# A change to a kernel

A Trainium2 kernel in raw Bass. Each change is traced through the code before it is run; then its result is given, and at the end why.

## The inputs

From the reference program:

~~~python
kernel_name = 'mk_perceiver_d1_seqx_r4_c2b384'
~~~

The reference program's inputs, by name, type and shape:

~~~text
x: float32 [32, 32, 256]
ctx_1024: float32 [32, 257, 256]
L0_xattn_Wq: float32 [256, 256]
L0_xattn_bq: float32 [256]
L0_xattn_Wk: float32 [256, 256]
L0_xattn_bk: float32 [256]
L0_xattn_Wv: float32 [256, 256]
L0_xattn_bv: float32 [256]
L0_attn_Wq: float32 [256, 1024]
L0_attn_Wk: float32 [256, 1024]
L0_attn_Wv: float32 [256, 1024]
L0_attn_Wo: float32 [1024, 256]
L0_attn_W_feat: float32 [64, 128]
L0_ffn_w1: float32 [1024, 256]
L0_ffn_w2: float32 [256, 1024]
~~~

## The kernel

This version passes the check below. Parts that the changes do not touch are left out, as marked.

~~~python
from contextlib import ExitStack
import concourse.bass as bass
import numpy as np
from concourse import mybir
F32 = mybir.dt.float32
F32R = mybir.dt.float32r
BF16 = mybir.dt.bfloat16
ALU = mybir.AluOpType
ACT = mybir.ActivationFunctionType
AX = mybir.AxisListType
P = 128
B, T, D = 32, 32, 256
L = 257
NG = B * T // P
BG = P // T
PT = 2 * T
DC = D // P
H, HD, NF = 16, 64, 128
E = H * HD
HALF_E = E // 2
PAIRS = H // 2
STEPS = 2 * PAIRS
HALF = NG // 2
TOK = HALF * P
VW = HD + 1
HID = 4 * D
HC = HID // P
LN_EPS, DEN_EPS, Q_EPS = 1e-5, 1e-6, 1e-5
# ... lines 29 to 35 stand in the diff
        def bank(name, shape, dt=F32):
            return stack.enter_context(nc.psum_tensor(name, shape, dt))
        base = (nc.sbuf_base + 63) // 64 * 64
        size = {F32: 4, F32R: 4, BF16: 2}
# ... lines 40 to 42 left out
            def take(self, name, shape, dt=F32):
                t = nc.alloc_sbuf_tensor_at(name, shape, dt, offset=self.at)
                self.at += (int(np.prod(shape[1:])) * size[dt] + 31) // 32 * 32
                return t
        keep = Region(base)
        res = keep.take("res", [P, NG, D])
        nT_hi = keep.take("nT_hi", [P, DC, NG * P], F32R)
        nT_lo = keep.take("nT_lo", [P, DC, NG * P], F32R)
        wp_raw = keep.take("wp_raw", [P, 2, DC, P])
        w1q = keep.take("w1q", [P, DC, HID], BF16)
        w2q = keep.take("w2q", [P, HC, D], BF16)
        ident = keep.take("ident", [P, P])
        identb = keep.take("identb", [P, P], BF16)
# ... lines 56 to 60 left out
        ones = keep.take("ones", [P, P])
        wp_hi = keep.take("wp_hi", [P, 2, DC, P], F32R)
        wp_lo = keep.take("wp_lo", [P, 2, DC, P], F32R)
        mh = keep.take("mh", [P, NG])
        lnm = keep.take("lnm", [P, 3, NG, 2])
        lnv = keep.take("lnv", [P, 3, NG])
        lnr = keep.take("lnr", [P, 3, NG])
        lns = keep.take("lns", [P, 3, NG, 6])
        sm = keep.take("sm", [P, 8, NG])
        wsum = keep.take("wsum", [P, 8])
# ... lines 71 to 73 left out
        bqk = keep.take("bqk", [P, 4, DC])
# ... lines 75 to 79 left out
        wv_hi = keep_v.take("wv_hi", [P, DC, E], F32R)
        wv_lo = keep_v.take("wv_lo", [P, DC, E], F32R)
# ... lines 82 to 90 left out
        z2 = Region(work_at)
        x_hi = [[z2.take(f"x_hi{h}{t}", [P, TOK], F32R) for t in range(2)] for h in range(2)]
        x_lo = [[z2.take(f"x_lo{h}{t}", [P, TOK], F32R) for t in range(2)] for h in range(2)]
        sq_hi = [[z2.take(f"sq_hi{h}{t}", [P, TOK], F32R) for t in range(2)] for h in range(2)]
        sq_lo = [[z2.take(f"sq_lo{h}{t}", [P, TOK], F32R) for t in range(2)] for h in range(2)]
        sq = [[z2.take(f"sq{h}{t}", [P, TOK]) for t in range(2)] for h in range(2)]
        w1_raw = z2.take("w1_raw", [P, DC, HID])
        w2_raw = z2.take("w2_raw", [P, HC, D])
        smk = [z2.take(f"smk{h}", [P, 2 * HALF, PT]) for h in range(2)]
        z = Region(work_at)
        wv_raw = z.take("wv_raw", [P, DC, E])
        xwq = z.take("xwq", [P, DC, D])
        xwk = z.take("xwk", [P, DC, D])
        xwv = z.take("xwv", [P, DC, D])
# ... lines 105 to 112 stand in the diff
        xT_lo = z.take("xT_lo", [P, DC, TOK], F32R)
        qkT = [z.take(f"qkT{i}", [P, DC, TOK]) for i in range(2)]
# ... lines 115 to 125 stand in the diff
        xr3 = z3.take("xr3", [P, D])
        aq = z3.take("aq", [P, D], BF16)
# ... lines 128 to 134 left out
        assert top <= nc.sbuf_usable_end, (top, nc.sbuf_usable_end)
        b0, b1, b2, b3 = (bank(f"b{i}", [P, 512]) for i in range(4))
# ... lines 137 to 155 stand in the diff
        ln_var = [sem(f"ln_var{i}") for i in range(3)]
        ln_rstd = [sem(f"ln_rstd{i}") for i in range(3)]
        ln_out = [sem(f"ln_out{i}") for i in range(3)]
        t_sum = sem("t_sum")
        xT_mm, xT_h, xT_l = sem("xT_mm"), sem("xT_h"), sem("xT_l")
        qk_mm, qk_cp = sem("qk_mm"), sem("qk_cp")
        sc_mm, sc_bias, sc_exp = sem("sc_mm"), sem("sc_bias"), sem("sc_exp")
        pT_mm, pT_cp = sem("pT_mm"), sem("pT_cp")
        av_mm, av_cp, avT_mm, avT_h, avT_l = (sem(n) for n in ("av_mm", "av_cp", "avT_mm", "avT_h", "avT_l"))
        wv_mm, x1_cp = sem("wv_mm"), sem("x1_cp")
        nT_mm, nT_h, nT_l = sem("nT_mm"), sem("nT_h"), sem("nT_l")
        v_mm, v_cp = sem("v_mm"), sem("v_cp")
        w_split = sem("w_split")
        a_mm = sem("a_mm")
        x_h, x_l = sem("x_h"), sem("x_l")
        sq_f, sq_h, sq_l = sem("sq_f"), sem("sq_h"), sem("sq_l")
# ... lines 172 to 181 left out
        def _(sp):
            def load_ctx(g):
                if g >= CB:
                    sp.wait_ge(sc_mm, g - CB + 1)
                sp.dma_start(cT[g % CB][:], ctxT[:, BG * g:BG * (g + 1), :].rearrange(
                    "(c p) b k -> p c b k", p=P)).then_inc(ld_cT[g % CB], 16)
                if g >= CB:
                    sp.wait_ge(av_mm, g - CB + 1)
                sp.dma_start(cn[g % CB][:], ctx[BG * g:BG * (g + 1), 0:2 * P, :].rearrange(
                    "b (p c) d -> p b c d", c=2)).then_inc(ld_cn[g % CB], 16)
            def load_pair(p):
# ... lines 193 to 218 stand in the diff
                load_ctx(g)
            sp.wait_ge(av_cp, NG)
            sp.dma_start(w1_raw[:], w1T.rearrange("(c p) n -> p c n", p=P)).then_inc(ld_w1, 16)
            sp.dma_start(w2_raw[:], w2T.rearrange("(c p) n -> p c n", p=P)).then_inc(ld_w2, 16)
            sp.dma_start(wo[:], aWo.rearrange("(c p) n -> p c n", p=P)).then_inc(ld_wo, 16)
# ... lines 224 to 227 left out
            for g in range(NG):
                sp.wait_ge(fin_r, g + 1)
                sp.dma_start(outv[g], fin[g % 2][:]).then_inc(stored[g % 2], 16)
            for s in stored:
                sp.wait_ge(s, 16 * NG // 2)
        @block.gpsimd
# ... lines 234 to 264 stand in the diff
                pool.wait_ge(ld_qk, p * 32 + 32)
                ones_c = ones[:].rearrange("p (c n) -> p c n", c=1).broadcast_to([P, DC, P])
                for t in range(2):
                    nc.gpsimd.tensor_tensor(wp_hi[:, t], wp_raw[:, t], ones_c, ALU.mult).then_inc(w_split, 1)
                for t in range(2):
                    pool.wait_ge(w_split, p * 4 + 1 + t)
# ... lines 271 to 282 stand in the diff
                    pool.wait_ge(sq_f, 2 * s + t + 1)
                    pool.wait_ge(sq_h, 2 * s + t + 1)
# ... lines 285 to 317 left out
                    round_a(i)
        @block.scalar
# ... lines 320 to 338 stand in the diff
                    act.wait_ge(pT_mm, g - 1)
                    act.wait_ge(av_cp, g - 1)
                nc.scalar.activation(prob[g % 2][:, 0:L], b1[:, 0:L], ACT.Exp, bias=sm[:, 2, g:g + 1],
                                     accum_out=sm[:, 3, g:g + 1]).then_inc(sc_exp, 1)
            def pTc(g):
                act.wait_ge(pT_mm, g + 1)
                if g >= 1:
                    act.wait_ge(av_mm, g)
                copy(pT[:], b3[:, 0:2 * P]).then_inc(pT_cp, 1)
            def avT(g):
# ... lines 349 to 358 stand in the diff
                    act.wait_ge(setup_pool, 2)
                copy(va[:, g, hh * 8:hh * 8 + 8, 0:HD], (b2[:], b6)[hh].rearrange("p (h d) -> p h d", d=HD)
                     ).then_inc(v_cp, 1)
            def weight_sum(n, raw, junk_out, load):
                act.wait_ge(load, 16)
                nc.scalar.activation(junk_out, raw, ACT.Abs, accum_out=wsum[:, n:n + 1]).then_inc(w_sum, 1)
            def squares(s):
                for t in range(2):
                    act.wait_ge(a_mm, s * 2 + 1 + t)
# ... lines 368 to 405 stand in the diff
                for t in range(2):
                    for a in range(2):
                        act.wait_ge(f_mm, 4 * s + 2 * t + a + 1)
                        nc.scalar.activation(phi[s % 2][t][a][:], (b2, b3)[a][:], ACT.Exp).then_inc(f_exp, 1)
            for i in range(1, STEPS + 1):
# ... lines 411 to 416 stand in the diff
                    act.wait_ge(o_mm, g - 1)
                copy(yT[g % 2][:, 0:4, :], b0[:]).then_inc(yT_a, 1)
# ... lines 419 to 461 left out
        def _(dve):
            count = [0]
            def link(ins):
                count[0] += 1
                ins.then_inc(dve_step, 1)
                dve.wait_ge(dve_step, count[0])
# ... lines 468 to 472 left out
            def stats(n, g0, g1):
                for g in range(g0, g1):
                    mark(nc.vector.bn_stats(lns[:, n, g, :], res[:, g, :]))
                settle()
                for g in range(g0, g1):
                    mark(nc.vector.bn_aggr(lnm[:, n, g, :], lns[:, n, g, :]))
                settle()
# ... lines 480 to 540 stand in the diff
                link(nc.vector.tensor_reduce(sm[:, 0, g:g + 1], b1[:, 0:L], AX.X, ALU.max))
                link(nc.vector.tensor_tensor(sm[:, 1, g:g + 1], sm[:, 0, g:g + 1], sm[:, 5, g:g + 1], ALU.add))
                nc.vector.tensor_tensor(sm[:, 2, g:g + 1], sm[:, 5, g:g + 1], sm[:, 1, g:g + 1],
                                        ALU.subtract).then_inc(sc_bias, 1)
            def avc(g):
                dve.wait_ge(av_mm, g + 1)
                if g >= 1:
                    dve.wait_ge(avT_mm, g)
                if g == 0:
                    dve.wait_ge(ld_cl, 16 * BG)
                nc.vector.scalar_tensor_tensor(out=av[:], in0=cl[:, g, :], scalar=prob[g % 2][:, L - 1:L],
# ... lines 552 to 567 stand in the diff
                mark(nc.vector.reciprocal(sm[:, 4, g:g + 1], sm[:, 3, g:g + 1]))
            def weight_scales():
                dve.wait_ge(w_bc, 1)
# ... lines 571 to 573 left out
                for at, half in ((4, 0.5), (6, -0.5)):
                    nc.vector.tensor_scalar(wsum[:, at:at + 2], wsum[:, 2:4], half, None, ALU.mult).then_inc(w_half, 1)
            def copies(s):
                for t in range(2):
# ... lines 578 to 616 stand in the diff
                    dve.wait_ge(n_mm, s - 1)
                nc.vector.tensor_tensor(
                    smk[s % 2][:], b45[:, s % 2, :].rearrange("p (g n) -> p g n", n=PT),
                    mask[:].rearrange("p (a n) -> p a n", a=1).broadcast_to([P, 2 * HALF, PT]),
                    ALU.mult).then_inc(s_mask, 1)
            def outputs(s):
# ... lines 623 to 630 left out
                for a in range(2):
                    nc.vector.tensor_tensor(
                        y[:, HALF * h:HALF * (h + 1), pair * P + a * HD:pair * P + (a + 1) * HD], acc[:, a, :, 0:HD],
                        rden[:, h, HALF * a:HALF * (a + 1)].rearrange("p (g o) -> p g o", o=1).broadcast_to([P, HALF, HD]),
                        ALU.mult).then_inc(n_y, 1)
# ... lines 636 to 642 stand in the diff
                if i >= 3:
                    outputs(i - 3)
# ... lines 645 to 697 left out
        def _(pe):
            def three(acc, l_hi, l_lo, r_hi, r_lo, first, last):
# ... lines 700 to 745 stand in the diff
                for c in range(DC):
                    for b in range(BG):
                        at = (g % HALF) * P + T * b
                        mm = pe.matmul(b1[T * b:T * (b + 1), 0:L], qkT[g // HALF][:, c, at:at + T],
                                       cT[g % CB][:, c, b, :], start=(c == 0), stop=(c == DC - 1))
                mm.then_inc(sc_mm, 1)
            def pTt(g):
                pe.wait_ge(sc_exp, g + 1)
                if g >= 1:
                    pe.wait_ge(pT_cp, g)
                for c in range(2):
                    mm = pe.transpose(b3[:, c * P:(c + 1) * P], prob[g % 2][:, c:2 * P:2], ident[:])
                mm.then_inc(pT_mm, 1)
            def avm(g):
                pe.wait_ge(pT_cp, g + 1)
                pe.wait_ge(ld_cn[g % CB], 16 * (g // CB + 1))
                if g >= 1:
                    pe.wait_ge(av_cp, g)
                for c in range(2):
                    for b in range(BG):
                        mm = pe.matmul(b4[T * b:T * (b + 1), 0:D], pT[:, c, T * b:T * (b + 1)],
                                       cn[g % CB][:, b, c, :], start=(c == 0), stop=(c == 1))
# ... lines 768 to 784 stand in the diff
                    mm = three(b0[:, 0:D], avT_hi[:, c, :], avT_lo[:, c, :], xwv_hi[:, c, :], xwv_lo[:, c, :],
                               c == 0, c == DC - 1)
                mm.then_inc(wv_mm, 1)
            def nT(g):
                pe.wait_ge(ln_out[1], g + 1)
# ... lines 790 to 802 stand in the diff
                    mm = three((b2[:], b6)[hh], nT_hi[:, c, g * P:(g + 1) * P], nT_lo[:, c, g * P:(g + 1) * P],
# ... lines 804 to 845 stand in the diff
                pe.wait_ge(sq_l, 2 * s + t + 1)
                terms = ((feat_hi, x_hi[h][t]), (feat_lo, x_hi[h][t]), (feat_hi, x_lo[h][t]),
                         (neg_half, sq_hi[h][t]), (neg_half, sq_lo[h][t]))
                for n, (w, v) in enumerate(terms):
                    for a in range(2):
                        if n == 0 and 4 * s + 2 * t + a >= 2:
                            pe.wait_ge(f_exp, 4 * s + 2 * t + a - 1)
                        rows = slice(HD * a, HD * (a + 1))
# ... lines 854 to 856 left out
            def attention(s):
# ... lines 858 to 861 left out
                for a in range(2):
                    for g in range(HALF):
                        for b in range(P // PT):
                            at = slice(g * P + b * PT, g * P + (b + 1) * PT)
# ... lines 866 to 868 left out
            def numerators(s):
# ... lines 870 to 873 left out
                for g in range(HALF):
                    for b, a in ((0, 0), (1, 1), (0, 1), (1, 0)):
                        keys = slice(PT * b, PT * (b + 1))
# ... lines 877 to 887 stand in the diff
            for i in range(2, STEPS):
                if i % 2 == 0:
                    pe.wait_ge(w_split, 2 * i + 4)
# ... lines 891 to 896 stand in the diff
                attention(i - 2)
# ... lines 898 to 973 left out
def kernel(**inputs):
# ... lines 975 to 977 left out
    ctx = a["ctx_1024"]
    rows = np.arange(P)
    key, query = rows[:, None] % PT, np.arange(PT)[None, :]
    causal = (key <= query) & (key // T == query // T)
    data = {
        "x": a["x"].reshape(B * T, D), "ctx": ctx, "ctxT": ctx.transpose(2, 0, 1),
        "xWq": a["L0_xattn_Wq"], "bq": a["L0_xattn_bq"].reshape(DC, P).T, "xWk": a["L0_xattn_Wk"], "bk": a["L0_xattn_bk"].reshape(DC, P).T,
        "xWvT": a["L0_xattn_Wv"].T, "bv": a["L0_xattn_bv"],
        "aWq": a["L0_attn_Wq"], "aWk": a["L0_attn_Wk"], "aWv": a["L0_attn_Wv"], "aWo": a["L0_attn_Wo"],
# ... lines 987 to 992 stand in the diff
    for name, v in data.items():
        v = np.ascontiguousarray(v)
# ... lines 995 to 1000 left out
~~~

## The check

Each version is built for the chip and then run in the instruction-level simulator with its race detector on. The run must end, and the outputs must be finite and agree with the reference within bounds. A version can fail by a data race, a semaphore race, a deadlock, NaN or inf, wrong values, a read of memory that it has not written, or a refusal by the build. The simulator fills memory that was never written with NaN and refuses most reads of bytes that still belong to an earlier tile.

## Change 1, to the kernel above

~~~diff
--- before.py
+++ after.py
@@ -29,7 +29,7 @@
 ROUND = 12582912.0
 CB = 3
 def build(nc, x, ctx, ctxT, xWq, bq, xWk, bk, xWvT, bv, aWq, aWk, aWv, aWo, Wf, w1T, w2T,
-          ident_d, mask_d, out):
+          ident_d, mask_d, seq_d, out):
     with ExitStack() as stack:
         def sem(name):
             return stack.enter_context(nc.semaphore(name))
@@ -105,8 +105,6 @@
         bvb = z.take("bvb", [P, D])
         m_hi = z.take("m_hi", [P, DC, D], F32R)
         m_lo = z.take("m_lo", [P, DC, D], F32R)
-        xwv_hi = z.take("xwv_hi", [P, DC, D], F32R)
-        xwv_lo = z.take("xwv_lo", [P, DC, D], F32R)
         v1b = z.take("v1b", [P, D + 2])
         xn = z.take("xn", [P, HALF, D])
         xT_hi = z.take("xT_hi", [P, DC, TOK], F32R)
@@ -115,11 +113,14 @@
         prob = [z.take(f"prob{i}", [P, L + 3]) for i in range(2)]
         pT = z.take("pT", [P, 2, P])
         cl = z.take("cl", [P, NG, D])
+        z.at = max(z.at, z2.at - 2 * size[F32] * 2 * HALF * PT)
+        xn2 = [z.take(f"xn2_{i}", [P, D]) for i in range(2)]
         z.at = max(z.at, z2.at)
+        xwv_hi = z.take("xwv_hi", [P, DC, D], F32R)
+        xwv_lo = z.take("xwv_lo", [P, DC, D], F32R)
         av = z.take("av", [P, D])
         avT_hi = z.take("avT_hi", [P, DC, P], F32R)
         avT_lo = z.take("avT_lo", [P, DC, P], F32R)
-        xn2 = [z.take(f"xn2_{i}", [P, D]) for i in range(2)]
         z3 = Region(work_at)
         yT = [z3.take(f"yT{i}", [P, HC, P]) for i in range(2)]
         xn3 = z3.take("xn3", [P, D])
@@ -137,19 +138,23 @@
         b45 = bank("b45", [P, 2, 512])
         b67 = bank("b67", [P, 2, 512])
         b4, b5, b6, b7 = b45[:, 0, :], b45[:, 1, :], b67[:, 0, :], b67[:, 1, :]
-        def xT_bank(g):
-            return b7 if g in (1, 3) else b6
-        def qk_bank(h, c):
-            return ((b0, b2), (b2, b6))[h][c][:, :]
-        ld_x = [sem(f"ld_x{i}") for i in range(2)]
-        ld_c, ld_small, ld_wv, ld_xwv, ld_w1, ld_w2, ld_qk, ld_wo, ld_cl = (
-            sem(n) for n in ("ld_consts", "ld_small", "ld_wv", "ld_xwv", "ld_w1", "ld_w2",
+        def qk_bank(j, m):
+            return (b7, b6)[m][:, 0:D] if j < 2 else b7[:, m * D:(m + 1) * D]
+        def proj_bank(s, t):
+            return (b5, b7)[t] if s == 0 else (b0, b1)[t][:]
+        ld_x = [sem(f"ld_x{i}") for i in range(3)]
+        ld_m, ld_bq, ld_bk, ld_ident, ld_bv = (sem(n) for n in ("ld_m", "ld_bq", "ld_bk", "ld_ident", "ld_bv"))
+        ld_c, ld_wv, ld_xwv, ld_w1, ld_w2, ld_qk, ld_wo, ld_cl = (
+            sem(n) for n in ("ld_consts", "ld_wv", "ld_xwv", "ld_w1", "ld_w2",
                              "ld_qk", "ld_wo", "ld_cl"))
         ld_cT = [sem(f"ld_cT{i}") for i in range(CB)]
         ld_cn = [sem(f"ld_cn{i}") for i in range(CB)]
         stored = [sem(f"stored{i}") for i in range(2)]
         dve_step = sem("dve_step")
-        setup_mm, setup_cp, setup_pool, setup_dve = (sem(n) for n in ("setup_mm", "setup_cp", "setup_pool", "setup_dve"))
+        setup_pool, setup_dve = sem("setup_pool"), sem("setup_dve")
+        m_mm, m_h, m_l = sem("m_mm"), sem("m_h"), sem("m_l")
+        u_mm, u_cp, v1_mm, v1_cp, id_cp = (sem(n) for n in ("u_mm", "u_cp", "v1_mm", "v1_cp", "id_cp"))
+        res_b = sem("res_b")
         wv_h, wv_l = sem("wv_h"), sem("wv_l")
         split1, w_sum, w_bc, w_scale, w_half, w_low, w_quant = (
             sem(n) for n in ("split1", "w_sum", "w_bc", "w_scale", "w_half", "w_low", "w_quant"))
@@ -193,26 +198,19 @@
                 for t, w in enumerate((aWq, aWk)):
                     sp.dma_start(wp_raw[:, t], w.rearrange("(c p) n -> p c n", p=P)[:, :, p * P:(p + 1) * P]
                                  ).then_inc(ld_qk, 16)
-            for h in range(2):
-                sp.dma_start(res[:, HALF * h:HALF * (h + 1), :], x.rearrange("(g p) d -> p g d", p=P)[
-                    :, HALF * h:HALF * (h + 1), :]).then_inc(ld_x[h], 16)
-            sp.dma_start(xwq[:], xWq.rearrange("(c p) d -> p c d", p=P)).then_inc(ld_small, 16)
-            sp.dma_start(xwk[:], xWk.rearrange("(c p) d -> p c d", p=P)).then_inc(ld_small, 16)
-            sp.dma_start(bqk[:, 0, :], bq).then_inc(ld_small, 16)
-            sp.dma_start(bqk[:, 1, :], bk).then_inc(ld_small, 16)
-            sp.dma_start(ident[:], ident_d).then_inc(ld_c, 16)
+            def load_x(n, g0, g1):
+                sp.dma_start(res[:, g0:g1, :], x.rearrange("(g p) d -> p g d", p=P)[:, g0:g1, :]).then_inc(ld_x[n], 16)
+            load_x(0, 0, 2)
+            sp.dma_start(xwk[:], xWk.rearrange("(c p) d -> p c d", p=P)).then_inc(ld_m, 16)
+            load_x(1, 2, 4)
+            load_ctx(0)
+            load_x(2, 4, NG)
+            load_ctx(1)
+            sp.dma_start(wv_raw[:], aWv.rearrange("(c p) n -> p c n", p=P)).then_inc(ld_wv, 16)
+            load_ctx(2)
             sp.dma_start(mask[:], mask_d).then_inc(ld_c, 16)
             sp.dma_start(feat[0:HD, :], Wf).then_inc(ld_c, 16)
             sp.dma_start(feat[HD:P, :], Wf).then_inc(ld_c, 16)
-            load_ctx(0)
-            for b in range(BG):
-                sp.dma_start(cl[T * b:T * (b + 1), :, :], ctx[:, 2 * P, :].rearrange(
-                    "(g b) d -> b g d", b=BG)[b:b + 1].broadcast_to([T, NG, D])).then_inc(ld_cl, 16)
-            sp.dma_start(xwv[:], xWvT.rearrange("(c p) d -> p c d", p=P)).then_inc(ld_xwv, 16)
-            sp.dma_start(bvb[:], bv.rearrange("(a d) -> a d", a=1).broadcast_to([P, D])).then_inc(ld_xwv, 16)
-            load_ctx(1)
-            load_ctx(2)
-            sp.dma_start(wv_raw[:], aWv.rearrange("(c p) n -> p c n", p=P)).then_inc(ld_wv, 16)
             for g in range(3, NG):
                 if g == NG - 2:
                     load_pair(0)
@@ -234,31 +232,38 @@
         def _(pool):
             nc.gpsimd.memset(ones[:], 1.0).then_inc(setup_pool, 1)
             nc.gpsimd.memset(va[:, :, :, HD:VW], 1.0).then_inc(setup_pool, 1)
-            pool.wait_ge(setup_dve, 1)
-            for h in range(2):
-                pool.wait_ge(ln_var[0], h + 1)
-                nc.gpsimd.tensor_tensor(lnr[:, 0, HALF * h:HALF * (h + 1)], lnv[:, 0, HALF * h:HALF * (h + 1)],
-                                        mh[:, 0:HALF], ALU.pow).then_inc(ln_rstd[0], 1)
+            def x_rstd(j):
+                pool.wait_ge(ln_var[0], j + 1)
+                nc.gpsimd.tensor_tensor(lnr[:, 0, 2 * j:2 * j + 2], lnv[:, 0, 2 * j:2 * j + 2],
+                                        mh[:, 0:2], ALU.pow).then_inc(ln_rstd[0], 1)
             def add_bias(g):
                 pool.wait_ge(ln_out[0], g + 1)
                 if g == 0:
-                    pool.wait_ge(ld_xwv, 32)
-                nc.gpsimd.tensor_tensor(res[:, g, :], res[:, g, :], bvb[:], ALU.add).then_inc(setup_pool, 1)
+                    pool.wait_ge(ld_bv, 16)
+                nc.gpsimd.tensor_tensor(res[:, g, :], res[:, g, :], bvb[:], ALU.add).then_inc(res_b, 1)
             def rstd(n, g):
                 pool.wait_ge(ln_var[n], g + 1)
                 nc.gpsimd.tensor_tensor(lnr[:, n, g:g + 1], lnv[:, n, g:g + 1], mh[:, 0:1],
                                         ALU.pow).then_inc(ln_rstd[n], 1)
-            add_bias(0)
-            pool.wait_ge(ld_xwv, 32)
+            def x2_norm(g):
+                pool.wait_ge(ln_rstd[1], g + 1)
+                if g >= 2:
+                    pool.wait_ge(nT_mm, g - 1)
+                nc.gpsimd.tensor_scalar(xn2[g % 2][:], res[:, g, :], lnm[:, 1, g, 0:1], lnr[:, 1, g:g + 1],
+                                        ALU.subtract, ALU.mult).then_inc(ln_out[1], 1)
+            pool.wait_ge(setup_dve, 1)
+            x_rstd(0)
+            x_rstd(1)
+            pool.wait_ge(ln_out[0], 4)
+            pool.wait_ge(ld_xwv, 16)
             nc.gpsimd.tensor_copy(xwv_hi[:], xwv[:]).then_inc(split1, 1)
             pool.wait_ge(split1, 1)
-            nc.gpsimd.tensor_tensor(xwv_lo[:], xwv[:], xwv_hi[:].bitcast(F32), ALU.subtract).then_inc(split1, 1)
-            add_bias(1)
-            def split_wv(hh):
-                pool.wait_ge(wv_h, hh + 1)
-                cols = slice(HALF_E * hh, HALF_E * (hh + 1))
-                nc.gpsimd.tensor_tensor(wv_lo[:, :, cols], wv_raw[:, :, cols], wv_hi[:, :, cols].bitcast(F32),
-                                        ALU.subtract).then_inc(wv_l, 1)
+            for c in range(DC):
+                nc.gpsimd.tensor_tensor(xwv_lo[:, c], xwv[:, c], xwv_hi[:, c].bitcast(F32),
+                                        ALU.subtract).then_inc(split1, 1)
+            for g in range(3):
+                add_bias(g)
+            x_rstd(2)
             def split_pair(p, waits):
                 if waits is not None:
                     pool.wait_ge(a_mm, waits)
@@ -271,12 +276,16 @@
                     nc.gpsimd.tensor_tensor(wp_lo[:, t], wp_raw[:, t], wp_hi[:, t].bitcast(F32),
                                             ALU.subtract).then_inc(w_split, 1)
             for g in range(NG):
-                if g + 2 < NG:
-                    add_bias(g + 2)
                 rstd(1, g)
-                if g < 2:
-                    split_wv(g)
-                if g == NG - 2:
+                x2_norm(g)
+                if g == 0:
+                    add_bias(3)
+                if g == 1:
+                    x_rstd(3)
+                if 2 <= g < 4:
+                    add_bias(2 * g)
+                    add_bias(2 * g + 1)
+                if g == 4:
                     split_pair(0, None)
             def squares_low(s):
                 for t in range(2):
@@ -320,19 +329,20 @@
         def _(act):
             def copy(dst, src):
                 return nc.scalar.activation(dst, src, ACT.Copy)
-            def xT(g):
-                act.wait_ge(xT_mm, g + 1)
-                if g == HALF:
-                    act.wait_ge(qk_mm, 2)
-                copy(xT_hi[:, :, (g % HALF) * P:(g % HALF + 1) * P], xT_bank(g)[:, 0:D].rearrange(
-                    "p (c n) -> p c n", c=DC)).then_inc(xT_h, 1)
-            def qk(h):
-                for c in range(DC):
-                    act.wait_ge(qk_mm, 2 * h + c + 1)
-                    if h == 0 and c == 0:
-                        act.wait_ge(setup_cp, 4)
-                    nc.scalar.activation(qkT[h][:, c, :], qk_bank(h, c), ACT.Identity,
-                                         bias=bqk[:, 2, c:c + 1]).then_inc(qk_cp, 1)
+            def xT(j):
+                act.wait_ge(xT_mm, j + 1)
+                if j >= 2:
+                    act.wait_ge(qk_mm, 2 * j - 2)
+                copy(xT_hi[:, :, (j % 2) * 2 * P:(j % 2 + 1) * 2 * P], b5.rearrange("p (c n) -> p c n", c=DC)
+                     ).then_inc(xT_h, 1)
+            def qk(j):
+                at = (j % 2) * 2 * P
+                for m in range(DC):
+                    act.wait_ge(qk_mm, 2 * j + m + 1 if j < 2 else 2 * j + 2)
+                    if j == 0 and m == 0:
+                        act.wait_ge(u_cp, 1)
+                    nc.scalar.activation(qkT[j // 2][:, m, at:at + 2 * P], qk_bank(j, m), ACT.Identity,
+                                         bias=bqk[:, 2, m:m + 1]).then_inc(qk_cp, 1)
             def exp(g):
                 act.wait_ge(sc_bias, g + 1)
                 if g >= 2:
@@ -349,10 +359,10 @@
                 act.wait_ge(avT_mm, g + 1)
                 if g >= 1:
                     act.wait_ge(wv_mm, g)
-                copy(avT_hi[:], b5[:, 0:D]).then_inc(avT_h, 1)
+                copy(avT_hi[:], b4[:, D:2 * D]).then_inc(avT_h, 1)
             def nT(g):
                 act.wait_ge(nT_mm, g + 1)
-                copy(nT_hi[:, :, g * P:(g + 1) * P], b7[:, 0:D]).then_inc(nT_h, 1)
+                copy(nT_hi[:, :, g * P:(g + 1) * P], b0[:, D:2 * D]).then_inc(nT_h, 1)
             def vcopy(g, hh):
                 act.wait_ge(v_mm, 2 * g + hh + 1)
                 if g == 0:
@@ -368,38 +378,51 @@
                     if s >= 2:
                         act.wait_ge(sq_l, 2 * (s - 2) + t + 1)
                         act.wait_ge(f_mm, 4 * (s - 2) + 2 * t + 2)
-                    nc.scalar.activation(sq[s % 2][t][:], (b0, b1)[t][:], ACT.Square).then_inc(sq_f, 1)
-                    nc.scalar.activation(sq_hi[s % 2][t][:], (b0, b1)[t][:], ACT.Square).then_inc(sq_h, 1)
+                    nc.scalar.activation(sq[s % 2][t][:], proj_bank(s, t), ACT.Square).then_inc(sq_f, 1)
+                    nc.scalar.activation(sq_hi[s % 2][t][:], proj_bank(s, t), ACT.Square).then_inc(sq_h, 1)
             def split_wv(hh):
                 if hh == 0:
                     act.wait_ge(ld_wv, 16)
                 cols = slice(HALF_E * hh, HALF_E * (hh + 1))
                 copy(wv_hi[:, :, cols], wv_raw[:, :, cols]).then_inc(wv_h, 1)
-            for g in range(HALF):
-                xT(g)
+            act.dma_start(xwq[:], xWq.rearrange("(c p) d -> p c d", p=P)).then_inc(ld_m, 16)
+            act.dma_start(bqk[:, 0, :], bq).then_inc(ld_bq, 16)
+            act.dma_start(ident[:], ident_d).then_inc(ld_ident, 16)
+            act.dma_start(bqk[:, 1, :], bk).then_inc(ld_bk, 16)
+            act.dma_start(xwv[:], xWvT.rearrange("(c p) d -> p c d", p=P)).then_inc(ld_xwv, 16)
+            for b in range(BG):
+                act.dma_start(cl[T * b:T * (b + 1), :, :], ctx[:, 2 * P, :].rearrange(
+                    "(g b) d -> b g d", b=BG)[b:b + 1].broadcast_to([T, NG, D])).then_inc(ld_cl, 16)
+            act.dma_start(bvb[:], bv.rearrange("(a d) -> a d", a=1).broadcast_to([P, D])).then_inc(ld_bv, 16)
+            act.wait_ge(m_mm, 1)
+            copy(m_hi[:], b4.rearrange("p (c d) -> p c d", c=DC)).then_inc(m_h, 1)
+            xT(0)
             qk(0)
-            for i in range(NG + 4):
-                if 0 <= i - 4 < NG:
-                    nT(i - 4)
+            xT(1)
+            for i in range(NG + 2):
                 if 0 <= i - 1 < NG:
-                    pTc(i - 1)
+                    avT(i - 1)
+                if i < NG:
+                    exp(i)
+                if i == 0:
+                    qk(1)
                 if 0 <= i - 2 < NG:
-                    avT(i - 2)
-                if i < HALF:
-                    xT(HALF + i)
-                if i < NG:
-                    exp(i)
-                if i == 2 or i == 3:
-                    split_wv(i - 2)
-                if i == NG + 3:
-                    weight_sum(0, w1_raw[:], w1q[:], ld_w1)
+                    vcopy(i - 2, 0)
+                if i < NG:
+                    pTc(i)
+                if i == 0 or i == 1:
+                    split_wv(i)
+                if i == 1 or i == 3:
+                    xT((i + 3) // 2)
+                if i == 2 or i == 4:
+                    qk((i + 2) // 2)
+                if i == NG + 1:
                     squares(0)
-                if 0 <= i - 4 < NG:
-                    vcopy(i - 4, 0)
-                    vcopy(i - 4, 1)
-                if i == HALF - 1:
-                    qk(1)
-            weight_sum(1, w2_raw[:], w2q[:], ld_w2)
+                if 0 <= i - 2 < NG:
+                    vcopy(i - 2, 1)
+                if 0 <= i - 1 < NG:
+                    nT(i - 1)
+            weight_sum(0, w1_raw[:], w1q[:], ld_w1)
             def features(s):
                 if s >= 2:
                     act.wait_ge(s_mm, s - 1)
@@ -411,6 +434,8 @@
                 if i < STEPS:
                     squares(i)
                 features(i - 1)
+                if i == 1:
+                    weight_sum(1, w2_raw[:], w2q[:], ld_w2)
             def yTc(g):
                 act.wait_ge(yT_mm, 2 * g + 1)
                 if g >= 2:
@@ -480,61 +505,59 @@
                 nc.vector.tensor_scalar(lnv[:, n, g0:g1], lnm[:, n, g0:g1, 1], LN_EPS, None,
                                         ALU.add).then_inc(ln_var[n], 1)
             def normalise(dst, n, g):
-                dve.wait_ge(ln_rstd[n], g // HALF + 1 if n == 0 else g + 1)
+                dve.wait_ge(ln_rstd[n], g // 2 + 1 if n == 0 else g + 1)
                 return nc.vector.tensor_scalar(dst, res[:, g, :], lnm[:, n, g, 0:1], lnr[:, n, g:g + 1],
                                                ALU.subtract, ALU.mult)
             def x_norm(g):
                 if g >= HALF:
-                    dve.wait_ge(xT_mm, g - HALF + 1)
+                    dve.wait_ge(xT_mm, (g - HALF) // 2 + 1)
                     dve.wait_ge(t_sum, g - HALF + 1)
                 normalise(xn[:, g % HALF, :], 0, g).then_inc(ln_out[0], 1)
-            def xT(g):
-                dve.wait_ge(xT_h, g + 1)
-                if g == HALF:
-                    dve.wait_ge(qk_mm, 2)
-                at = slice((g % HALF) * P, (g % HALF + 1) * P)
-                nc.vector.tensor_tensor(xT_lo[:, :, at], xT_bank(g)[:, 0:D].rearrange("p (c n) -> p c n", c=DC),
+            def xT(j):
+                dve.wait_ge(xT_h, j + 1)
+                if j >= 2:
+                    dve.wait_ge(qk_mm, 2 * j - 2)
+                at = slice((j % 2) * 2 * P, (j % 2 + 1) * 2 * P)
+                nc.vector.tensor_tensor(xT_lo[:, :, at], b5.rearrange("p (c n) -> p c n", c=DC),
                                         xT_hi[:, :, at].bitcast(F32), ALU.subtract).then_inc(xT_l, 1)
             def t_dot(g):
                 dve.wait_ge(ln_out[0], g + 1)
-                dve.wait_ge(xT_mm, g + 1)
+                dve.wait_ge(xT_mm, g // 2 + 1)
                 nc.vector.tensor_tensor_reduce(xn[:, g % HALF, :], xn[:, g % HALF, :], v1b[:, 0:D], 1.0, 0.0, ALU.mult,
                                                ALU.add, sm[:, 6, g:g + 1]).then_inc(t_sum, 1)
+            def t_bias(j):
+                t_dot(2 * j)
+                t_dot(2 * j + 1)
+                dve.wait_ge(t_sum, 2 * j + 2)
+                link(nc.vector.tensor_scalar(sm[:, 5, 2 * j:2 * j + 2], sm[:, 6, 2 * j:2 * j + 2],
+                                             v1b[:, D:D + 1], None, ALU.add))
             nc.vector.memset(mh[:], -0.5).then_inc(setup_dve, 1)
             nc.vector.memset(neg_half[:].bitcast(F32), -0.5).then_inc(setup_dve, 1)
             dve.wait_ge(ld_x[0], 16)
-            stats(0, 0, HALF)
+            stats(0, 0, 2)
+            x_norm(0)
+            x_norm(1)
             dve.wait_ge(ld_x[1], 16)
-            stats(0, HALF, NG)
-            for g in range(HALF):
-                x_norm(g)
-            dve.wait_ge(ld_c, 64)
-            nc.vector.tensor_copy(identb[:], ident[:]).then_inc(setup_cp, 1)
-            dve.wait_ge(setup_mm, 1)
-            nc.vector.tensor_copy(m_hi[:], b4.rearrange("p (c d) -> p c d", c=DC)).then_inc(setup_cp, 1)
-            dve.wait_ge(setup_cp, 2)
+            stats(0, 2, 4)
+            dve.wait_ge(m_h, 1)
             nc.vector.tensor_tensor(m_lo[:], b4.rearrange("p (c d) -> p c d", c=DC), m_hi[:].bitcast(F32),
-                                    ALU.subtract).then_inc(setup_cp, 1)
-            dve.wait_ge(setup_mm, 2)
-            nc.vector.tensor_copy(bqk[:, 2, :], b5[:, 260:260 + 2 * DC].rearrange("p (c t) -> p c t", c=DC)[:, :, 0]
-                                  ).then_inc(setup_cp, 1)
-            nc.vector.tensor_copy(v1b[:], b5[:, 0:D + 2]).then_inc(setup_cp, 1)
-            for g in range(HALF):
-                xT(g)
-            dve.wait_ge(setup_cp, 5)
-            for g in range(HALF):
-                t_dot(g)
-            def t_bias(h):
-                dve.wait_ge(t_sum, HALF * (h + 1))
-                link(nc.vector.tensor_scalar(sm[:, 5, HALF * h:HALF * (h + 1)], sm[:, 6, HALF * h:HALF * (h + 1)],
-                                             v1b[:, D:D + 1], None, ALU.add))
+                                    ALU.subtract).then_inc(m_l, 1)
+            xT(0)
+            x_norm(2)
+            x_norm(3)
+            dve.wait_ge(u_mm, 1)
+            nc.vector.tensor_copy(bqk[:, 2, :], b2[:, 0:2 * DC].rearrange("p (c t) -> p c t", c=DC)[:, :, 0]
+                                  ).then_inc(u_cp, 1)
+            dve.wait_ge(v1_mm, 1)
+            nc.vector.tensor_copy(v1b[:], b3[:, 0:D + 2]).then_inc(v1_cp, 1)
+            dve.wait_ge(v1_cp, 1)
             t_bias(0)
-            x_norm(HALF)
+            xT(1)
             def avT(g):
                 dve.wait_ge(avT_h, g + 1)
                 if g >= 1:
                     dve.wait_ge(wv_mm, g)
-                nc.vector.tensor_tensor(avT_lo[:], b5[:, 0:D], avT_hi[:].bitcast(F32),
+                nc.vector.tensor_tensor(avT_lo[:], b4[:, D:2 * D], avT_hi[:].bitcast(F32),
                                         ALU.subtract).then_inc(avT_l, 1)
             def softmax_bias(g):
                 dve.wait_ge(sc_mm, g + 1)
@@ -552,16 +575,12 @@
                                                in1=b4[:, 0:D], op0=ALU.mult, op1=ALU.add).then_inc(av_cp, 1)
             def x1(g):
                 dve.wait_ge(wv_mm, g + 1)
-                dve.wait_ge(setup_pool, 3 + g)
+                dve.wait_ge(res_b, g + 1)
                 nc.vector.scalar_tensor_tensor(out=res[:, g, :], in0=b0[:, 0:D], scalar=sm[:, 4, g:g + 1],
                                                in1=res[:, g, :], op0=ALU.mult, op1=ALU.add).then_inc(x1_cp, 1)
-            def x2_norm(g):
-                if g >= 2:
-                    dve.wait_ge(nT_mm, g - 1)
-                normalise(xn2[g % 2][:], 1, g).then_inc(ln_out[1], 1)
             def nT(g):
                 dve.wait_ge(nT_h, g + 1)
-                nc.vector.tensor_tensor(nT_lo[:, :, g * P:(g + 1) * P], b7[:, 0:D].rearrange("p (c n) -> p c n", c=DC),
+                nc.vector.tensor_tensor(nT_lo[:, :, g * P:(g + 1) * P], b0[:, D:2 * D].rearrange("p (c n) -> p c n", c=DC),
                                         nT_hi[:, :, g * P:(g + 1) * P].bitcast(F32), ALU.subtract).then_inc(nT_l, 1)
             def inverse_sum(g):
                 dve.wait_ge(sc_exp, g + 1)
@@ -578,39 +597,61 @@
                     dve.wait_ge(sq_h, 2 * s + t + 1)
                     if s >= 2:
                         dve.wait_ge(f_mm, 4 * (s - 2) + 2 * t + 2)
-                    nc.vector.tensor_copy(x_hi[s % 2][t][:], (b0, b1)[t][:]).then_inc(x_h, 1)
+                    nc.vector.tensor_copy(x_hi[s % 2][t][:], proj_bank(s, t)).then_inc(x_h, 1)
                     dve.wait_ge(x_h, 2 * s + t + 1)
-                    nc.vector.tensor_tensor(x_lo[s % 2][t][:], (b0, b1)[t][:], x_hi[s % 2][t][:].bitcast(F32),
+                    nc.vector.tensor_tensor(x_lo[s % 2][t][:], proj_bank(s, t), x_hi[s % 2][t][:].bitcast(F32),
                                             ALU.subtract).then_inc(x_l, 1)
             def split_features():
                 link(nc.vector.tensor_copy(feat_hi[:], feat[:]))
                 mark(nc.vector.tensor_tensor(feat_lo[:], feat[:], feat_hi[:].bitcast(F32), ALU.subtract))
-            for i in range(NG + 4):
-                if 0 <= i - 2 < NG:
+            def split_wv_low(hh, c):
+                dve.wait_ge(wv_h, hh + 1)
+                cols = slice(HALF_E * hh, HALF_E * (hh + 1))
+                nc.vector.tensor_tensor(wv_lo[:, c, cols], wv_raw[:, c, cols], wv_hi[:, c, cols].bitcast(F32),
+                                        ALU.subtract).then_inc(wv_l, 1)
+            for i in range(NG + 2):
+                if i < NG:
+                    softmax_bias(i)
+                if 0 <= i - 1 < NG:
+                    avT(i - 1)
+                if i == 0:
+                    t_bias(1)
+                    dve.wait_ge(ld_x[2], 16)
+                    stats(0, 4, 6)
+                if i == 1:
+                    split_wv_low(0, 0)
+                if i == 2:
+                    split_wv_low(1, 0)
+                    split_wv_low(1, 1)
+                if i == 3:
+                    x_norm(6)
+                    x_norm(7)
+                if i == 3 or i == 4:
+                    t_bias(i - 1)
+                if i < NG:
+                    inverse_sum(i)
+                if 0 <= i - 1 < NG:
                     settle()
-                    avc(i - 2)
-                if 0 <= i - 4 < NG:
-                    nT(i - 4)
-                if 0 <= i - 2 < NG:
-                    avT(i - 2)
-                if i < HALF:
-                    xT(HALF + i)
-                if i < NG:
-                    softmax_bias(i)
-                    inverse_sum(i)
-                if 0 <= i - 2 < NG:
-                    x1(i - 2)
-                    dve.wait_ge(x1_cp, i - 1)
-                    stats(1, i - 2, i - 1)
-                    x2_norm(i - 2)
-                if i < HALF:
-                    t_dot(HALF + i)
-                    if i < HALF - 1:
-                        x_norm(HALF + i + 1)
-                    else:
-                        t_bias(1)
-                if i == HALF:
+                    x1(i - 1)
+                    dve.wait_ge(x1_cp, i)
+                    stats(1, i - 1, i)
+                if i == 2:
+                    stats(0, 6, 8)
+                if i == 1 or i == 3:
+                    xT((i + 3) // 2)
+                if i < NG:
+                    avc(i)
+                if i == 0:
+                    x_norm(4)
+                    x_norm(5)
+                if i == 1:
+                    split_wv_low(0, 1)
+                if i == 5:
+                    nc.vector.tensor_copy(identb[:], ident[:]).then_inc(id_cp, 1)
+                    dve.wait_ge(ld_c, 48)
                     split_features()
+                if 0 <= i - 1 < NG:
+                    nT(i - 1)
             def masked(s):
                 dve.wait_ge(s_mm, s + 1)
                 if s >= 2:
@@ -636,7 +677,7 @@
             copies(0)
             for i in range(1, STEPS):
                 copies(i)
-                if i == 1:
+                if i == 2:
                     weight_scales()
                 if i >= 2:
                     masked(i - 2)
@@ -700,46 +741,59 @@
                 pe.matmul(acc, l_hi, r_lo, start=first, stop=False)
                 pe.matmul(acc, l_lo, r_hi, start=False, stop=False)
                 return pe.matmul(acc, l_hi, r_hi, start=False, stop=last)
-            pe.wait_ge(ld_small, 64)
+            def warm(n):
+                for _ in range(n):
+                    pe.matmul(b1[:, 0:P], ones[:], ones[:], start=True, stop=True)
+            pe.wait_ge(setup_pool, 1)
+            warm(20)
+            pe.wait_ge(ld_m, 32)
             for m in range(DC):
                 for c in range(DC):
                     mm = pe.matmul(b4[:, m * D:(m + 1) * D], xwq[:, c, m * P:(m + 1) * P], xwk[:, c, :],
                                    start=(c == 0), stop=(c == DC - 1))
-            mm.then_inc(setup_mm, 1)
-            for c in range(DC):
-                pe.matmul(b5[:, 0:D], bqk[:, 1, c:c + 1].broadcast_to([P, P]), xwq[:, c, :],
-                          start=(c == 0), stop=(c == DC - 1))
-            for c in range(DC):
-                pe.matmul(b5[:, D:D + 2], bqk[:, 1, c:c + 1].broadcast_to([P, P]),
-                          bqk[:, 0, c:c + 1].broadcast_to([P, 2]), start=(c == 0), stop=(c == DC - 1))
-            for m in range(DC):
+            mm.then_inc(m_mm, 1)
+            def bias_u():
+                pe.wait_ge(ld_bq, 16)
+                for m in range(DC):
+                    for c in range(DC):
+                        mm = pe.matmul(b2[:, 2 * m:2 * m + 2], xwk[:, c, m * P:(m + 1) * P],
+                                       bqk[:, 0, c:c + 1].broadcast_to([P, 2]), start=(c == 0), stop=(c == DC - 1))
+                mm.then_inc(u_mm, 1)
+            def bias_v1():
+                pe.wait_ge(ld_bk, 16)
                 for c in range(DC):
-                    mm = pe.matmul(b5[:, 260 + 2 * m:262 + 2 * m], xwk[:, c, m * P:(m + 1) * P],
+                    pe.matmul(b3[:, 0:D], bqk[:, 1, c:c + 1].broadcast_to([P, P]), xwq[:, c, :],
+                              start=(c == 0), stop=(c == DC - 1))
+                for c in range(DC):
+                    mm = pe.matmul(b3[:, D:D + 2], bqk[:, 1, c:c + 1].broadcast_to([P, P]),
                                    bqk[:, 0, c:c + 1].broadcast_to([P, 2]), start=(c == 0), stop=(c == DC - 1))
-            mm.then_inc(setup_mm, 1)
-            def xT(g):
-                pe.wait_ge(ln_out[0], g + 1)
-                if g == 0:
-                    pe.wait_ge(ld_c, 64)
-                if g >= 2:
-                    pe.wait_ge(xT_l, g - 1 if g < HALF else g)
-                for c in range(DC):
-                    mm = pe.transpose(xT_bank(g)[:, c * P:(c + 1) * P], xn[:, g % HALF, c * P:(c + 1) * P], ident[:])
+                mm.then_inc(v1_mm, 1)
+            def xT(j):
+                pe.wait_ge(ln_out[0], 2 * j + 2)
+                if j == 0:
+                    pe.wait_ge(ld_ident, 16)
+                if j >= 1:
+                    pe.wait_ge(xT_l, j)
+                for k in range(2):
+                    for c in range(DC):
+                        mm = pe.transpose(b5[:, c * D + k * P:c * D + (k + 1) * P],
+                                          xn[:, (2 * j + k) % HALF, c * P:(c + 1) * P], ident[:])
                 mm.then_inc(xT_mm, 1)
-            def qk(h):
-                pe.wait_ge(xT_l, HALF * (h + 1))
-                if h == 0:
-                    pe.wait_ge(setup_cp, 3)
+            def qk(j):
+                pe.wait_ge(xT_l, j + 1)
+                if j == 0:
+                    pe.wait_ge(m_l, 1)
+                if j >= 1:
+                    pe.wait_ge(qk_cp, 2 * j)
+                at = slice((j % 2) * 2 * P, (j % 2 + 1) * 2 * P)
                 for m in range(DC):
-                    if h == 1:
-                        pe.wait_ge(qk_cp, 2)
                     for c in range(DC):
-                        mm = three(qk_bank(h, m), m_hi[:, c, m * P:(m + 1) * P], m_lo[:, c, m * P:(m + 1) * P],
-                                   xT_hi[:, c, :], xT_lo[:, c, :], c == 0, c == DC - 1)
+                        mm = three(qk_bank(j, m), m_hi[:, c, m * P:(m + 1) * P], m_lo[:, c, m * P:(m + 1) * P],
+                                   xT_hi[:, c, at], xT_lo[:, c, at], c == 0, c == DC - 1)
                     mm.then_inc(qk_mm, 1)
             def scores(g):
-                if g == 0 or g == HALF:
-                    pe.wait_ge(qk_cp, 2 * (g // HALF) + 2)
+                if g % 2 == 0:
+                    pe.wait_ge(qk_cp, g + 2)
                 pe.wait_ge(ld_cT[g % CB], 16 * (g // CB + 1))
                 if g >= 1:
                     pe.wait_ge(sc_exp, g)
@@ -768,17 +822,15 @@
                 mm.then_inc(av_mm, 1)
             def avTt(g):
                 pe.wait_ge(av_cp, g + 1)
-                if g == 0:
-                    pe.wait_ge(setup_cp, 5)
                 if g >= 1:
                     pe.wait_ge(avT_l, g)
                 for c in range(DC):
-                    mm = pe.transpose(b5[:, c * P:(c + 1) * P], av[:, c * P:(c + 1) * P], ident[:])
+                    mm = pe.transpose(b4[:, D + c * P:D + (c + 1) * P], av[:, c * P:(c + 1) * P], ident[:])
                 mm.then_inc(avT_mm, 1)
             def wv(g):
                 pe.wait_ge(avT_l, g + 1)
                 if g == 0:
-                    pe.wait_ge(split1, 2)
+                    pe.wait_ge(split1, 3)
                 if g >= 1:
                     pe.wait_ge(x1_cp, g)
                 for c in range(DC):
@@ -790,13 +842,13 @@
                 if g >= 1:
                     pe.wait_ge(nT_l, g)
                 for c in range(DC):
-                    mm = pe.transpose(b7[:, c * P:(c + 1) * P], xn2[g % 2][:, c * P:(c + 1) * P], ident[:])
+                    mm = pe.transpose(b0[:, D + c * P:D + (c + 1) * P], xn2[g % 2][:, c * P:(c + 1) * P], ident[:])
                 mm.then_inc(nT_mm, 1)
             def values(g, hh):
                 pe.wait_ge(nT_l, g + 1)
                 if g == 0:
-                    pe.wait_ge(wv_l, hh + 1)
-                    pe.wait_ge(qk_cp, 4)
+                    pe.wait_ge(wv_l, 2 * hh + 2)
+                    pe.wait_ge((u_cp, qk_cp)[hh], (1, 4)[hh])
                 if g >= 1:
                     pe.wait_ge(v_cp, 2 * g + hh - 1)
                 for c in range(DC):
@@ -804,42 +856,49 @@
                                wv_hi[:, c, 512 * hh:512 * (hh + 1)], wv_lo[:, c, 512 * hh:512 * (hh + 1)],
                                c == 0, c == DC - 1)
                 mm.then_inc(v_mm, 1)
-            def project(s, h):
-                for t in range(2):
+            def project(s, h, ts=(0, 1)):
+                for t in ts:
                     for c in range(DC):
-                        mm = three((b0, b1)[t][:], wp_hi[:, t, c, :], wp_lo[:, t, c, :],
+                        mm = three(proj_bank(s, t), wp_hi[:, t, c, :], wp_lo[:, t, c, :],
                                    nT_hi[:, c, TOK * h:TOK * (h + 1)], nT_lo[:, c, TOK * h:TOK * (h + 1)],
                                    c == 0, c == DC - 1)
                     mm.then_inc(a_mm, 1)
-            for g in range(HALF):
-                xT(g)
+            xT(0)
+            bias_u()
+            warm(4)
             qk(0)
-            for i in range(NG + 4):
+            bias_v1()
+            xT(1)
+            for i in range(NG + 2):
+                if i < NG:
+                    scores(i)
+                if i == 0:
+                    qk(1)
                 if 0 <= i - 1 < NG:
-                    pTt(i - 1)
+                    avTt(i - 1)
                 if 0 <= i - 2 < NG:
-                    avTt(i - 2)
-                if i < NG:
-                    scores(i)
-                if i < HALF:
-                    xT(HALF + i)
-                if 0 <= i - 4 < NG:
-                    values(i - 4, 0)
+                    values(i - 2, 0)
+                if 0 <= i - 1 < NG:
+                    wv(i - 1)
+                if i == 1 or i == 3:
+                    xT((i + 3) // 2)
+                if i == 2 or i == 4:
+                    qk((i + 2) // 2)
+                if i < NG:
+                    pTt(i)
                 if 0 <= i - 2 < NG:
-                    wv(i - 2)
+                    values(i - 2, 1)
+                if i == NG:
+                    pe.wait_ge(w_split, 4)
+                    pe.wait_ge(xT_l, 4)
+                    project(0, 0, (0,))
+                if i < NG:
+                    avm(i)
                 if 0 <= i - 1 < NG:
-                    avm(i - 1)
-                if 0 <= i - 4 < NG:
-                    values(i - 4, 1)
-                if i == HALF - 1:
-                    qk(1)
-                if 0 <= i - 3 < NG:
-                    nT(i - 3)
-                if i == NG + 2:
-                    pe.wait_ge(w_split, 4)
-                    pe.wait_ge(x1_cp, NG)
-                    pe.wait_ge(sc_exp, NG)
-                    project(0, 0)
+                    nT(i - 1)
+                if i == NG:
+                    pe.wait_ge(qk_cp, 8)
+                    project(0, 0, (1,))
             def exponents(s, t):
                 h = s % 2
                 pe.wait_ge(x_l, 2 * s + t + 1)
@@ -877,11 +936,7 @@
                         mm = pe.matmul(b67[keys, a, g * VW:(g + 1) * VW], smk[h][keys, a * HALF + g, :],
                                        va[keys, HALF * h + g, pair * 2 + a, :], start=True, stop=True)
                 mm.then_inc(n_mm, 1)
-            pe.wait_ge(x_l, 2)
-            pe.wait_ge(sq_h, 2)
             project(1, 1)
-            pe.wait_ge(w_sum, 2)
-            pe.matmul(b5[:, 508:510], ones[:], wsum[:, 0:2], start=True, stop=True).then_inc(w_bc, 1)
             pe.wait_ge(v_cp, 2 * NG - 1)
             exponents(0, 0)
             exponents(0, 1)
@@ -891,6 +946,9 @@
                 pe.wait_ge(x_l, 2 * i)
                 pe.wait_ge(sq_h, 2 * i)
                 project(i, i % 2)
+                if i == 2:
+                    pe.wait_ge(w_sum, 2)
+                    pe.matmul(b5[:, 508:510], ones[:], wsum[:, 0:2], start=True, stop=True).then_inc(w_bc, 1)
                 exponents(i - 1, 0)
                 if i == 3:
                     pe.wait_ge(w_scale, 1)
@@ -987,6 +1045,7 @@
         "Wf": a["L0_attn_W_feat"], "w1T": a["L0_ffn_w1"].T, "w2T": a["L0_ffn_w2"].T,
         "ident_d": np.eye(P, dtype=np.float32),
         "mask_d": causal.astype(np.float32) / NF,
+        "seq_d": (rows[:, None] // T == np.arange(BG)[None, :]).astype(np.float32),
     }
     nc = bacc.Bacc("TRN2", target_bir_lowering=False, num_devices=1)
     arrays, args = {}, {}
~~~

### Trace

**Step 1, inventory.**
- Signature and data: `seq_d` is added to both and read nowhere printed.
- Layout: `xwv_hi/lo` move past `z2.at`; `xn2` moves to `z2.at` minus 4096 bytes.
- Banks and semaphores: `qk_bank` uses b7/b6, new `proj_bank` uses b5/b7 for s=0, transposes of x use b5, avT uses the upper half of b4, nT the upper half of b0. `setup_cp/setup_mm/ld_small` go; `m_*`, `u_*`, `v1_*`, `id_cp`, `res_b`, `ld_m/bq/bk/ident/bv` arrive.
- SP and ACT: x comes in three loads; seven kinds of load move to ACT.
- Pool: rstd by pairs, `x2_norm` arrives, `split_wv` leaves, `xwv_lo` in two parts.
- ACT, DVE, PE: pairs j=0..3 replace single groups, loops shrink to NG+2=10 trips, `warm` is new, `w_bc` moves to i=2.

**Step 2, layout.** z2 sums to 40960 for its x/sq tiles, 16384 for w1_raw and w2_raw, 4096 for smk: 61440 bytes. z through `cl` ends at 52320. So `xn2` starts at max(52320, 57344)=57344 and covers exactly smk[0], clear of w2_raw (49152–57344). w1_raw starts at 40960 and overlaps the end of qkT, prob, pT and cl. Its load follows `sp.wait_ge(av_cp, NG)`, after the last reads of all four. `smk[0]` is written by `masked(0)` behind `s_mm`, far after nT(7). z grows by about 2 KiB; the regions of lines 82–90 and the value of `top` are not printed, so the total cannot be formed.

**Step 3, early overwrites by z2 tiles.** `squares(0)` now runs on ACT at i=9 and writes sq_hi[0] at 16384–20480, over m_hi, m_lo and the start of v1b. Can qk(3) or t_dot(7) still read? It waits `a_mm`; PE issued `project(0,0,(0,))` after qk(3) (i=4) and after values(6,0), which waits nT_l 7, produced by DVE after t_bias(3) (i=4). sq[0] covers qkT, whose last reader scores(7) precedes the projection. DVE's x_hi covers wv_raw, whose ACT readers were waited on through wv_h. Pool's sq_lo waits sq_f and sq_h. x_lo[1] covers xwv and bvb; x1(7) needed res_b 8 and wv needed split1 3. All of these overlaps are ordered.

**Step 4, b4.** avm(i) writes columns 0:D, avTt(i-1) writes D:2D, ACT and DVE read D:2D, avc reads 0:D. PE in trip i: avTt(i-1) waits av_cp i, so avc(i-1) is done; wv(i-1) waits avT_l i, so both avT readers are done before avm(i). DVE's avT waits avT_h, which separates it from ACT. At the start qk(0) waits m_l 1, so the m readers end before avm(0). PSUM collisions are by bank and quadrant in the Trainium skill's "PSUM — Partial Sum Buffer", so disjoint columns would not suffice; these waits do.

**Step 5, b0.** Suspicion: wv(i) may start while ACT or DVE still reads b0[D:2D] for nT(i-1), since wv itself waits only avT_l and x1_cp. In trip i+1 PE issues values(i-1,0) first, which waits nT_l i. Trip 2: values(0,0) waits nT_l 1, then wv(1). For wv(7) at i=8, values(6,0) waits nT_l 7. project(1,1) on b0 follows values(7,·), which waits nT_l 8. In the other direction nT(g) waits ln_out[1] g+1, which Pool raises only after x1(g) and its statistics. That suspicion falls to the issue order plus the nT_l wait.

**Step 6, b1, b2, b3.** `warm` writes b1 from `ones` behind setup_pool 1, before scores(0), on the same engine. b2: bias_u is read under u_mm; values(0,0) waits u_cp 1. b3: v1 is copied before sc_bias 1 on DVE, and pTt(0) waits sc_exp 1, which follows sc_bias. exponents(0) waits v_cp 15, the last b2 read; pT_cp 8 was waited on by avm(7).

**Step 7, b5, b6, b7.** xT(j) waits xT_l j, so one pair holds b5 at a time; columns c·256+k·128 match the rearrange. qk j=0,1: m0 in b7, m1 in b6. j=2,3: both in b7; could ACT read m0 while PE writes m1? `2 * j + 2` makes it wait for both. The second start clears bits, not data, and m0 is complete. qk(j) waits qk_cp 2j. values(0,1) on b6 waits qk_cp 4. project t=0 waits xT_l 4, t=1 waits qk_cp 8. The removed x_l/sq_h waits before project(1,1) guarded the old shared b0/b1, and s=0 now uses b5/b7. w_bc writes b5 after project(2), behind x_l 4 and sq_h 4; attention(1) comes after `pe.wait_ge(w_scale, 1)` at i=3.

**Step 8, new names and first writers.** PE waits ld_m 32 for both halves, ld_bq before u, ld_bk before v1, ld_ident before xT(0). identb reads ident on DVE at i=5: DVE waited xT_h, ACT waited xT_mm, PE waited ld_ident. `id_cp` has no printed waiter, but PE later waits on many DVE increments issued after that copy. ld_c now totals 48, and the wait is 48. ACT's first qk waits u_cp for bqk[:,2]. Pool's `x2_norm` reads lnr behind ln_rstd[1] and xn2 reuse behind nT_mm g-1; all its operands are in SBUF.

**Step 9, do the engines block?** Prelude: x_norm(0,1) need Pool x_rstd(0); PE xT(0), ACT xT(0), DVE xT(0) follow; x_norm(2,3) give ln_out 4, which frees Pool and PE xT(1).
- Trip 0: t_bias(1) needs xT_mm 2 from the prelude; x_norm(4,5) need x_rstd(2), which needs the stats of the same trip, issued earlier.
- Trip 1: PE xT(2) needs ln_out 6, from DVE trip 0. x1(0) needs res_b 1.
- Trip 2: values(0,1) needs wv_l 4, raised by DVE before its inverse_sum. stats(0,6,8) comes before trip 3.
- Trip 3: x_norm(6) needs ln_rstd[0] 4; Pool issues x_rstd(3) after x2_norm(1), from DVE trip 2. t_bias(2) needs xT_mm 3.
- Trip 4: x1(3) needs res_b 4, issued after x2_norm(0). softmax_bias(4) uses t_bias(2). scores(4) needs qk_cp 6 from trip 2.
- Trips 6 and 7: scores(6) needs qk_cp 8 from trip 4; x1(6) needs res_b 7, after x2_norm(3).
- Trip 8: w_split 4 comes from Pool after x2_norm(4), fed by load_pair(0) at g=6.
- Tail: w_bc needs w_sum 2, from ACT at i=1 after features(0), whose f_mm precedes on PE. DVE weight_scales at i=2 follows copies(2), fed by project(2), issued before w_bc.
Pool's later rounding (lines 285–317) is left out, so its place against w_scale cannot be tested.

**Step 10, x-path reuse.** xT_hi columns for j=2 wait qk_mm 2, for j=3 qk_mm 4. x_norm(g≥4) waits xT_mm and t_sum g-3. add_bias(g) waits ln_out[0] g+1, after stats and the norm have read res. Each reuse has its own count.

**Step 11, weighing.** No printed line gives a race, a cycle or an unwritten read. The riskiest new access is wv(i) into b0 beside the nT readers, closed by `pe.wait_ge(nT_l, g + 1)` in values(i-1,0) before it. What remains open is the unprinted space total and the unprinted Pool rounding. The forecast is a pass.

Verdict before the run: it passes the check (chance of passing: 80 in 100).

### Result

The version passed the check. It also gave the right result on a Trainium2 chip.

## Why change 1 passed

A near version failed with a data race:

~~~text
RaceCondition: Single-core race (core 0)
READ(res_49) without proper synchronization with prior op WRITE(res_49) that updates ld_x2 to 16, but this READ only waited on ld_x2 >= 0. The prior op is SDMA packets on HWDGE queue of SP (qSPDynamicHW) engines 0,1,2,3,4,5,6,7,8,9,10,11,12,13,14,15 (#5 on engine 0).
Prior Instruction I-164 :  SP DMACopy out=[dt.float32@res_49_set+1024:[[2048, 128], [256, 4], [1, 256]]] in=[dt.float32@in_x_set+131072:[[256, 128], [32768, 4], [1, 256]]] queue=qSPDynamicHW mode=Copy oob_is_err=True cce_op=AluOpType.bypass single_packet=False ant_dge_precooked=True  update:S[ld_x2]+=16
[cut]
~~~

From that version to this one:

~~~diff
--- before.py
+++ after.py
@@ -617,4 +617,5 @@
                 if i == 0:
                     t_bias(1)
+                    dve.wait_ge(ld_x[2], 16)
                     stats(0, 4, 6)
                 if i == 1:
~~~

The easiest break is the third x load. The change splits x into three DMAs, each with its own semaphore: `load_x(2, 4, NG)` fills `res` groups 4 to 7 and raises `ld_x[2]`. Its first reader is `stats(0, 4, 6)` in trip 0 of DVE's main loop, where `bn_stats` reads `res[:, g, :]`. The prelude's waits on `ld_x[0]` and `ld_x[1]` cover groups 0 to 3 only. The added `dve.wait_ge(ld_x[2], 16)` orders that read. `stats(0, 6, 8)` follows it on DVE, and Pool's bias additions come through `ln_out[0]`.

The near version lacks only that line. Its message names I-164, which writes at element offset 1024, that is 4 groups of 256, for 4 groups, and a read that "only waited on ld_x2 >= 0", so no wait at all. The reader is cut; likely it is the `bn_stats` of group 4.

The deciding rule is on the skill's DMA page: data has landed only when that DMA's full count of 16 has arrived, and completion is not FIFO per issuing engine. The waits on `ld_x[0]` and `ld_x[1]`, whose loads were issued before the third, therefore prove nothing about it.

The new bank sharing also holds in the code: `values(i - 2, 0)` waits `nT_l` before `wv(i - 1)` rewrites b0. No near run tests that.

The trace in hindsight. The reasons are sound but incomplete. No step takes up `ld_x[2]`: step 1 notes "x comes in three loads", step 8 checks other load semaphores, and step 9 treats the stats of trip 0 as a matter of order only. The near run shows the omitted line was the exposed one.

Step 5 settled the riskiest bank, b0. Step 3 is wrong on one point: "sq[0] covers qkT, whose last reader scores(7)". Bytes 32768 to 36864 meet only `qkT[0]` and 32 bytes of `xT_lo`, and `qkT[0]` is last read by `scores(3)`. The order still holds.

The pass settles the doubts about the unprinted space total and Pool rounding for this build and run.

To carry over. When one load is split into several DMAs with separate semaphores, list each part's first reader and find that part's own wait to the full count before it; a wait on a part issued earlier does not cover it.
